# A change to a kernel

A Trainium2 kernel in raw Bass for eight cores. Each change is traced through the code before it is run; then its result is given, and at the end why.

## The inputs

From the reference program:

~~~python
kernel_name = 'mk_prb_d1_jaxref_1024_c77b11'
def setup_inputs(seed: int = 0):
    np.random.seed(seed)
    _w = jnp.asarray
    def _L0_attn_setup():
        import jax, jax.numpy as jnp
        import numpy as np
        B, T, D = (2, 2048, 1024)
        H, DK, DV, M = (4, 256, 256, 256)
        GATE_NORM = 8.0
        SCALE = 1.0
        EPS = 1e-05
        def _gsa(q, k, v, s, f, scale):
            Bb, Hh = (q.shape[1], q.shape[2])
            gk = jnp.exp(f)
            def step1(S, inp):
                qt, kt, st, gt = inp
                S = S * gt[..., None, :] + kt[..., :, None] * st[..., None, :]
                return (S, jnp.einsum('bhk,bhkm->bhm', qt * scale, S))
            S0k = jnp.zeros((Bb, Hh, DK, M), q.dtype)
            _, ok = jax.lax.scan(step1, S0k, (q, k, s, gk))
            qv = jax.nn.softmax(ok, axis=-1)
            def step2(S, inp):
                qt, st, vt, gt = inp
                S = S * gt[..., :, None] + st[..., :, None] * vt[..., None, :]
                return (S, jnp.einsum('bhm,bhmv->bhv', qt, S))
            S0v = jnp.zeros((Bb, Hh, M, DV), q.dtype)
            _, ov = jax.lax.scan(step2, S0v, (qv, s, v, gk))
            return ov
        key = jax.random.key(seed)
        ks = jax.random.split(key, 7)
        w = lambda k, shp: jax.random.normal(k, shp, dtype=jnp.float32) * 0.02
        return {'hidden_states': jax.random.normal(ks[0], (B, T, D), dtype=jnp.float32), 'Wq': w(ks[1], (H * DK, D)), 'Wk': w(ks[2], (H * DK, D)), 'Wv': w(ks[3], (H * DV, D)), 'Wf': w(ks[4], (H * M, D)), 'g_w': jnp.ones((H * DV,), dtype=jnp.float32), 'Wo': w(ks[5], (D, H * DV))}
    _L0_attn_in = _L0_attn_setup()
    def _L0_ffn_setup():
        import jax, jax.numpy as jnp
        import numpy as np
        HIDDEN = 1024
        INNER = 4096
        def _weight_quant(w):
            scale = 1.0 / jnp.clip(jnp.mean(jnp.abs(w)), 1e-05)
            wq = jnp.clip(jnp.round(w * scale), -1.0, 1.0) / scale
            return w + jax.lax.stop_gradient(wq - w)
        def _act_quant(x):
            scale = 127.0 / jnp.clip(jnp.max(jnp.abs(x), axis=-1, keepdims=True), 1e-05)
            xq = jnp.clip(jnp.round(x * scale), -128.0, 127.0) / scale
            return x + jax.lax.stop_gradient(xq - x)
        def _bitlinear(x, w):
            return jnp.einsum('bsi,oi->bso', _act_quant(x), _weight_quant(w))
        key = jax.random.key(seed)
        k0, k1, k2, k3 = jax.random.split(key, 4)
        x = jax.random.normal(k0, (4, 2048, HIDDEN), dtype=jnp.float32)
        w_gate = jax.random.normal(k1, (INNER, HIDDEN), dtype=jnp.float32) / np.sqrt(HIDDEN)
        w_up = jax.random.normal(k2, (INNER, HIDDEN), dtype=jnp.float32) / np.sqrt(HIDDEN)
        w_down = jax.random.normal(k3, (HIDDEN, INNER), dtype=jnp.float32) / np.sqrt(INNER)
        return {'x': x, 'w_gate': w_gate, 'w_up': w_up, 'w_down': w_down}
    _L0_ffn_in = _L0_ffn_setup()
    _d = {
        "L0_attn_hidden_states": _L0_attn_in["hidden_states"],
        "L0_attn_Wq": _L0_attn_in["Wq"],
        "L0_attn_Wk": _L0_attn_in["Wk"],
        "L0_attn_Wv": _L0_attn_in["Wv"],
        "L0_attn_Wf": _L0_attn_in["Wf"],
        "L0_attn_g_w": _L0_attn_in["g_w"],
        "L0_attn_Wo": _L0_attn_in["Wo"],
        "L0_ffn_w_gate": _L0_ffn_in["w_gate"],
        "L0_ffn_w_up": _L0_ffn_in["w_up"],
        "L0_ffn_w_down": _L0_ffn_in["w_down"],
    }
    _x0 = _d["L0_attn_hidden_states"]
    _d["L0_attn_hidden_states"] = jax.random.normal(jax.random.fold_in(jax.random.key(seed), 1), (4, 4096, 1024), dtype=_x0.dtype)
    del _x0
    return _d
~~~

## The kernel

This version passes the check below. Parts that the changes do not touch are left out, as marked.

~~~python
import numpy as np
from contextlib import ExitStack
import concourse.bass as bass
import concourse.mybir as mybir
from concourse.bass_utils import run_bass_kernel_spmd
F32 = mybir.dt.float32
F32R = mybir.dt.float32r
BF16 = mybir.dt.bfloat16
FP8 = mybir.dt.float8e4
F5 = float(np.float32(1e-5))
I8 = mybir.dt.int8
AF = mybir.ActivationFunctionType
# ... lines 13 to 17 left out
NP = 16
NO = 16
INNER = 4096
COMPUTE_SIGNALS = [
    "const_gp", "const_dv",
    "bn", "ln_stat", "ln_var", "ln_rstd", "ln_out", "xn_tr", "xnT",
# ... lines 24 to 31 stand in the diff
    "px", "xa", "gu_ps", "sg", "gu", "gmax", "gq", "q8", "qb_act", "qb_gp", "dn_ps", "ob",
# ... lines 33 to 45 left out
    def wait_ge(self, name, count):
        if count > self.seen.get(name, 0):
            self.seen[name] = count
            self.e.wait_ge(self.sems[name], count)
# ... lines 50 to 55 left out
        self.at = {}
# ... lines 57 to 107 left out
def hsl(h):
    return slice(h * 512, (h + 1) * 512)
def v3(ap, b):
    return ap.rearrange("p (b f) -> p b f", b=b)
def heads(ap, n, o):
    return ap.rearrange("p (h x) -> p h x", h=n)[:, :, o:o + 256]
def build_nc():
# ... lines 115 to 135 left out
    with es:
        S = {n: es.enter_context(nc.semaphore("s_" + n))
             for n in COMPUTE_SIGNALS + DMA_SIGNALS + TILE_FREE}
        cur = [16512]
        def at(name, cols, dt, off=None):
            size = {F32: 4, F32R: 4, BF16: 2, FP8: 1, I8: 1}[dt] * cols
            if off is None:
                off = cur[0]
                cur[0] += (size + 31) // 32 * 32
            return nc.alloc_sbuf_tensor_at(name, [128, cols], dt, offset=off).ap()
        identb = at("identb", 128, BF16)
        utb = at("utb", 128, BF16)
        UT = at("UT", 128, F32R)
        SL = at("SL", 128, F32R)
# ... lines 150 to 158 left out
        wsc = at("wsc", 12, F32)
# ... lines 160 to 166 stand in the diff
        assert cur[0] <= 16512 + 3936
# ... lines 168 to 175 left out
        wk = at("wk", 8192, BF16, W0 + 16384)
# ... lines 177 to 179 left out
        wo = at("wo", 8192, BF16, WO0)
# ... lines 181 to 190 left out
        STf = at("STf", 4096, F32, S0)
        S1b = at("S1b", 2048, BF16, S0 + 16384)
        S2b = at("S2b", 2048, BF16, S0 + 20480)
        bc = [X0]
        def bt_(name, cols, dt):
            size = {F32: 4, F32R: 4, BF16: 2, FP8: 1, I8: 1}[dt] * cols
            off = bc[0]
            bc[0] += size
            assert bc[0] <= X0 + 69632
            return at(name, cols, dt, off)
        b_e = [bt_("b_e%d" % i, 512, F32) for i in range(2)]
        b_sp = bt_("b_sp", 1024, F32R)
# ... lines 203 to 213 stand in the diff
        b_kt = bt_("b_kt", 2048, BF16)
        b_QT = bt_("b_QT", 1024, BF16)
        b_KV = bt_("b_KV", 2048, BF16)
        b_qT = bt_("b_qT", 1024, BF16)
        b_bt = bt_("b_bt", 512, BF16)
        b_oT = [bt_("b_oT%d" % i, 1024, BF16) for i in range(2)]
        b_wo = bt_("b_wo", 1024, F32)
# ... lines 221 to 231 left out
        ps = nc.alloc_psum_tensor("ps", [128, 4096], F32).ap()
        bank = [ps[:, i * 512:(i + 1) * 512] for i in range(8)]
# ... lines 234 to 272 left out
                q.wait_ge("tile_free%d" % (k % 4), k // 4 + 1)
# ... lines 274 to 282 stand in the diff
            def mm(out, lhsT, rhs, start, stop):
                return e.matmul(out=out, lhsT=lhsT, rhs=rhs, start=start, stop=stop,
                                skip_group_check=True)
# ... lines 286 to 321 left out
            def scale_sum(m, b):
                q.wait_ge("wtot", m + 1)
# ... lines 324 to 330 stand in the diff
            def a2_kv(n):
                half, i = n // NP, n % NP
                for w in range(2):
# ... lines 334 to 338 left out
                    elif r - 4 == 46:
# ... lines 340 to 347 left out
            def a2_sum(n):
                half, j = n // NP, n % NP
# ... lines 350 to 353 left out
                for g in range(4):
# ... lines 355 to 357 left out
                    if n == NP:
                        q.wait_ge("st_out", g + 1)
# ... lines 360 to 363 left out
            def proj(c, b, wt, h, name):
                q.wait_ge(*own_xT(c))
                for kc in range(8):
                    p = mm(bank[b], xnTb[c % 2][:, kc * 128:(kc + 1) * 128],
                           wt[:, kc * 1024 + h * 512:kc * 1024 + (h + 1) * 512],
                           kc == 0, kc == 7)
                p.then_inc(S[name])
            def F_(c, h):
# ... lines 372 to 402 stand in the diff
                           True, True)
                p.then_inc(S["dc_ps"])
# ... lines 405 to 417 stand in the diff
                        p = mm(b[:, j * 128:(j + 1) * 128],
                               wq[:, kc * 1024 + col:kc * 1024 + col + 128],
# ... lines 420 to 437 stand in the diff
                q.wait_ge("k", 2 * c + h + 1)
                if c == 0:
                    q.wait_ge("st_out", 8)
                else:
                    q.wait_ge("up", 8 * (c - 1) + (6, 7)[h])
                for j in range(4):
                    o = (2 * h + j // 2) * 512 + (j % 2) * 128
                    tr(b[:, j * 128:(j + 1) * 128], b_KV[:, o:o + 128])
                q.wait_ge("st", 2 * c + h + 1)
# ... lines 447 to 449 left out
                p.then_inc(S["kt_ps"])
            def AT_(c):
                q.wait_ge("kt", 2 * c + 2)
                q.wait_ge("q", 2 * c + 2)
                if c > 0:
                    q.wait_ge("up", 8 * c)
# ... lines 456 to 461 left out
            def ok_(c, g):
                q.wait_ge("at", c + 1)
                q.wait_ge("st", 2 * c + g + 1)
                if g == 0:
                    q.wait_ge("kt", 2 * c + 1)
                q.wait_ge("s1b", 2 * c + g + 1)
                for hh in range(2):
                    h = 2 * g + hh
                    o = bank[4 + g][:, hh * 256:(hh + 1) * 256]
                    mm(o, b_at[:, h * 128:(h + 1) * 128],
                       b_st[c % 2][:, h * 256:(h + 1) * 256], True, False)
                    for j in range(2):
                        p = mm(o, b_QT[:, h * 256 + j * 128:h * 256 + (j + 1) * 128],
                               S1b[:, h * 512 + j * 256:h * 512 + (j + 1) * 256],
                               False, j == 1)
# ... lines 477 to 483 stand in the diff
                        q.wait_ge("s1b", 2)
                    q.wait_ge("kt", 2 * c + 2)
                elif g == 1:
                    q.wait_ge("at", c + 1)
                elif g in (2, 7):
                    q.wait_ge("up", 8 * c + (1 if g == 2 else 5))
                elif g == 3:
                    q.wait_ge("qT", 2 * c + 1)
                elif g == 4:
                    q.wait_ge("qT", 2 * c + 2)
                elif g == 5:
# ... lines 495 to 501 stand in the diff
                if c == NO - 1:
# ... lines 503 to 506 left out
                elif g == 0:
                    q.wait_ge("ok", 2 * c + 1)
                else:
                    q.wait_ge("up", 8 * c + 2)
# ... lines 511 to 514 left out
            def BT_(c, g, b):
# ... lines 516 to 521 left out
                elif g == 0:
                    q.wait_ge("ok", 2 * c + 2)
                else:
                    q.wait_ge("up", 8 * c + 3)
                for hh in range(2):
                    h = 2 * g + hh
                    for j in range(2):
                        p = mm(bank[b][:, hh * 128:(hh + 1) * 128], stT_of(h, j),
                               b_qT[:, h * 256 + j * 128:h * 256 + (j + 1) * 128],
# ... lines 531 to 542 stand in the diff
                q.wait_ge("bt", 2 * c + g + 1)
                for hh in range(2):
                    h = 2 * g + hh
                    for vh in range(2):
                        o = bank[b][:, (hh * 2 + vh) * 128:(hh * 2 + vh + 1) * 128]
                        for j in range(2):
                            mm(o, S2b[:, h * 512 + j * 256 + vh * 128:
# ... lines 550 to 552 left out
                        p = mm(o, b_KV[:, h * 512 + 256 + vh * 128:h * 512 + 384 + vh * 128],
                               b_bt[:, h * 128:(h + 1) * 128], False, True)
# ... lines 555 to 561 stand in the diff
                    c = n // 2 - 1
                    if g == 0:
                        q.wait_ge("ov", 2 * c + 1)
                    else:
                        q.wait_ge("s1b", n)
                for h in (2 * g, 2 * g + 1):
                    for j in range(2):
                        for m in range(2):
                            o = (h % 2) * 512 + j * 256 + m * 128
                            w = h * 512 + m * 256 + j * 128
                            p = tr(bankb[b][:, o:o + 128], b_s1[:, w:w + 128])
                p.then_inc(S["s1_ps"])
            def gram(c):
                q.wait_ge("ov", 2 * c + 2)
                if c in (0, 7):
                    q.wait_ge("wscale", 3 if c == 0 else 5)
                o_ = b_oT[c % 2]
                for j in range(8):
# ... lines 580 to 594 stand in the diff
            def gu_(b, sl):
# ... lines 596 to 600 left out
                for m in range(2):
                    if b == 0:
                        if sl == 0:
                            q.wait_ge(("q", "v")[m], (32, 31)[m])
                        elif sl == 1:
                            q.wait_ge(("v", "kt")[m], 32)
                        else:
                            q.wait_ge(("sg", "gu")[m], sl - 1)
                    elif g == 2:
                        q.wait_ge(("ov", "bt")[m], (31, 32)[m])
# ... lines 611 to 618 left out
            def down(b):
                qT = qTs[b == NO - 1]
                for half in range(2):
                    if b == 0:
                        q.wait_ge(("qT", "wo")[half], 32)
                    else:
                        q.wait_ge("ob", 2 * (b - 1) + half + 1)
# ... lines 626 to 650 left out
# ... lines 651 to 662 stand in the diff
                s1_tr(h, (4, 6)[h])
            for s in range(NO - 1):
# ... lines 665 to 672 left out
# ... lines 673 to 691 stand in the diff
                K_(f, 0)
# ... lines 693 to 699 left out
                K_(f, 1)
# ... lines 701 to 714 left out
# ... lines 715 to 722 stand in the diff
# ... lines 723 to 728 left out
# ... lines 729 to 737 stand in the diff
# ... lines 738 to 744 left out
        def vector_program(e):
# ... lines 746 to 755 left out
            def stt(out, a, s, b, op0, op1, rev=False):
                return e.scalar_tensor_tensor(out=out, in0=a, scalar=s, in1=b, op0=op0,
                                              op1=op1, reverse0=rev)
            def ln_stats(n, dst):
                b = n % 2
                st = lnst[:, b * 12:b * 12 + 12]
                q.wait_ge(*x_landed(n))
                e.bn_stats(out=st[:, 0:6], in_=xin[b][:, 0:512]).then_inc(S["bn"])
                e.bn_stats(out=st[:, 6:12], in_=xin[b][:, 512:1024]).then_inc(S["bn"])
                q.wait_ge("bn", 2 * n + 2)
                e.bn_aggr(out=dst, in_=st).then_inc(S["ln_stat"])
            def ln_apply(n, dst, nb):
                q.wait_ge("ln_rstd", n + 1)
                ts(xnb[nb], xin[n % 2], dst[:, 0:1], ALU.subtract,
                   s2=dst[:, 1:2], op1=ALU.mult).then_inc(S["ln_out"])
# ... lines 771 to 788 left out
            def a_w(j):
                q.wait_ge("a_ds", j + 1)
                stt(wall[:, (15 - j) * 1024:(16 - j) * 1024], a_e0[1], 1.0, a_ds,
                    ALU.subtract, ALU.mult, rev=True).then_inc(S["a_w"])
            def bg(place):
                for what, k in plan.at.get(place, []):
# ... lines 795 to 805 left out
                    elif kind == "wo":
                        q.wait_ge("gw", 16)
                        q.wait_ge(*landed)
                        ts(wo[:, j * 1024:(j + 1) * 1024], stg[b], gwc[:, j:j + 1],
                           ALU.mult).then_inc(S["tile_free%d" % b])
# ... lines 811 to 823 left out
                    elif kind == "quant" and m < 2 and j == 8:
                        scale_out(m + 1, 7)
            def scale_out(m, b):
                q.wait_ge("wmm", m + 1)
                ts(wsc[:, m:m + 1], bank[b][:, 0:1], 512.0 / (INNER * D), ALU.mult,
# ... lines 829 to 847 stand in the diff
                cp(b_kt[:, h * 1024:(h + 1) * 1024], bankb[KT_BANK(c, h)]).then_inc(S["kt"])
            def s1_tr(n, b):
                q.wait_ge("s1_ps", n + 1)
# ... lines 851 to 854 left out
            def AT_(c):
# ... lines 856 to 858 left out
                tt(v3(b_at, 4), v3(bank[3], 4),
                   utb.unsqueeze(1).to_broadcast([128, 4, 128]), ALU.mult).then_inc(S["at"])
            def ok_(c, g):
                okv = b_ok[:, hsl(g)]
                q.wait_ge("ok_ps", 2 * c + g + 1)
                q.wait_ge("df", 2 * c + g + 1)
                q.wait_ge("qt", 2 * (c - 1) + g + 1)
                tt(okv, bank[4 + g], b_df[c % 2][:, hsl(g)], ALU.mult).then_inc(S["ok"])
# ... lines 867 to 870 left out
            def qt_(c, g):
# ... lines 872 to 877 left out
                for hh in range(2):
                    h = 2 * g + hh
                    w = slice(h * 256, (h + 1) * 256)
                    p = stt(b_qt[:, w], b_ok[:, w], rinv[:, h:h + 1], b_df[c % 2][:, w],
                            ALU.mult, ALU.mult)
                p.then_inc(S["qt"])
            def qT_(c, g, b):
                q.wait_ge("qT_ps", 2 * c + g + 1)
                q.wait_ge("ov_ps", 2 * (c - 1) + g + 1)
                cp(b_qT[:, hsl(g)], bankb[b][:, 0:512]).then_inc(S["qT"])
            def BT_(c, g, b):
                q.wait_ge("bt_ps", 2 * c + g + 1)
                q.wait_ge("ov_ps", 2 * (c - 1) + g + 1)
# ... lines 891 to 907 stand in the diff
                q.wait_ge("a0", 16 * c)
                q.wait_ge("rr", c)
                e.scalar_tensor_tensor(out=b_wo[:, 0:128], in0=bank[7][:, 0:128],
                                       scalar=1.0 / D, in1=identb, op0=ALU.mult,
                                       op1=ALU.mult, accum_out=ssq[:, 0:1]
                                       ).then_inc(S["ssq"])
            def prep_x(b):
# ... lines 915 to 926 left out
                tt(col[0], col[0], mean, ALU.subtract).then_inc(S["px"])
                q.wait_ge("px", n + 2)
                tt(col[1], mean, col[1], ALU.subtract).then_inc(S["px"])
# ... lines 930 to 932 left out
                ts(col[0], col[0], rstd, ALU.mult, s2=1e-5, op1=ALU.max).then_inc(S["px"])
# ... lines 934 to 936 left out
                ts(col[2], wsc[:, 0:1], col[0], ALU.mult, s2=1.0 / 127.0,
                   op1=ALU.mult).then_inc(S["px"])
                ts(col[3], wsc[:, 1:2], col[0], ALU.mult, s2=1.0 / 127.0,
                   op1=ALU.mult).then_inc(S["px"])
                q.wait_ge("px", n + 7)
                ts(col[1], col[1], rstd, ALU.mult, s2=127.0, op1=ALU.mult).then_inc(S["px"])
# ... lines 943 to 945 left out
                ts(x8, x, mean, ALU.subtract, s2=col[1], op1=ALU.mult).then_inc(S["px"])
# ... lines 947 to 965 left out
            def gu_quant(b):
# ... lines 967 to 980 left out
                ts(ccol[:, k + 13:k + 14], m, wsc[:, 2:3], ALU.mult, s2=1.0 / 127.0,
                   op1=ALU.mult).then_inc(S["gq"])
                q.wait_ge("gq", n + 3)
                ts(col0, col0, col3, ALU.mult, s2=127.0, op1=ALU.mult).then_inc(S["gq"])
                q.wait_ge("gq", n + 5)
                for i in range(4):
                    w = slice(i * 1024, (i + 1) * 1024)
                    q.wait_ge(("qb_act", "qb_gp")[i % 2], 2 * (b - 1) + i // 2 + 1)
                    ts(q8[:, w], gu[:, w], col0, ALU.mult).then_inc(S["q8"])
            def down(b):
                s = b % 2
                for half in range(2):
                    i = s * 2 + half
                    q.wait_ge("dn_ps", 2 * b + half + 1)
# ... lines 995 to 997 left out
                    stt(ob[i], bank[(5, 7)[half]], ccol[:, s * 20 + 13:s * 20 + 14],
                        xa[s][:, hsl(half)], ALU.mult, ALU.add).then_inc(S["ob"])
# ... lines 1000 to 1002 left out
            cp(SL, scr).then_inc(S["const_dv"])
            cp(ones2, onesf[:, 0:2]).then_inc(S["const_dv"])
            ts(scr2, scr, -1.0, ALU.mult, s2=1.0, op1=ALU.add).then_inc(S["const_dv"])
            q.wait_ge("const_dv", 3)
            cp(UT, scr2).then_inc(S["const_dv"])
# ... lines 1008 to 1028 left out
            for n in range(1, 2 * NP):
# ... lines 1030 to 1036 stand in the diff
            for h in range(2):
# ... lines 1038 to 1040 left out
            for s in range(NO - 1):
# ... lines 1042 to 1049 left out
                qt_(c, 0)
# ... lines 1051 to 1057 stand in the diff
                BT_(c, 0, 5)
                up_(c, 2)
                qT_(c, 1, 3)
# ... lines 1061 to 1067 stand in the diff
                    own_apply(s + 2)
# ... lines 1069 to 1118 left out
        def scalar_program(e):
            q = Waits(e, S)
            def act(out, in_, func, **kw):
                return e.activation(out=out, in_=in_, func=func, **kw)
# ... lines 1123 to 1126 left out
            def ln_rstd(n, dst):
# ... lines 1128 to 1132 left out
                act(dst[:, 1:2], lnv[:, b:b + 1], AF.Exp, scale=-0.5).then_inc(S["ln_rstd"])
# ... lines 1134 to 1138 left out
            def a_soft(i):
                q.wait_ge("a_f", i + 1)
                q.wait_ge("a_sp", i)
                act(a_e0[0], pairF[i % 2], AF.Exp, scale=-1.0).then_inc(S["a_e"])
# ... lines 1143 to 1146 left out
            def a_decay(j):
                q.wait_ge("a_sp", j + 1)
                q.wait_ge("a_w", j)
                act(a_e0[1], a_sp[j % 3], AF.Exp, scale=-0.125).then_inc(S["a_e1"])
                q.wait_ge("a_suf", j + 1)
                act(a_ds, pairS, AF.Exp, scale=-0.125).then_inc(S["a_ds"])
            def a2_kv(n):
                for w in range(2):
# ... lines 1155 to 1158 left out
                    act(heads(kv2[n % 2], 2, 256 * w), v3(bank[r % 4], 2),
                        AF.Silu).then_inc(S["kv"])
            def a2_out(half):
                q.wait_ge("st_sum", 16 * half + 16)
                q.wait_ge("a_w", 16)
                for g in range(4):
                    act(STf[:, (4 * half + g) * 512:(4 * half + g + 1) * 512], bank[4 + g],
                        AF.Copy).then_inc(S["st_out"])
            def bg(place):
                for what, k in plan.at.get(place, []):
# ... lines 1169 to 1177 left out
                    elif kind == "quant":
                        q.wait_ge("tile%d" % b, 16 * (k // 4 + 1))
                        q.wait_ge("wscale", 2 * m + 2)
                        act(stg[b], stg[b], AF.Copy,
                            scale=wsc[:, 4 + m:5 + m]).then_inc(S["scaled"])
# ... lines 1183 to 1210 stand in the diff
                    bank[7][:, 0:16].rearrange("p (j two) -> p j two", two=2)[:, :, 0],
                    AF.Exp, scale=-0.125).then_inc(S["dc"])
# ... lines 1213 to 1223 stand in the diff
                q.wait_ge("up_ps", 8 * (c - 1) + 4 * h + 4)
                q.wait_ge("ov_ps", 2 * (c - 1) + h + 1)
                act(heads(b_KV[:, h * 1024:(h + 1) * 1024], 2, 256), v3(bank[(1, 2)[h]], 2),
                    AF.Silu).then_inc(S["v"])
            def ok_(c, g):
                q.wait_ge("nmax", 2 * c + g + 1)
                q.wait_ge("rinv", 2 * (c - 1) + g + 1)
                for hh in range(2):
                    h = 2 * g + hh
                    okv = b_ok[:, h * 256:(h + 1) * 256]
                    p = act(okv, okv, AF.Exp, bias=nmax[:, h:h + 1],
                            accum_out=esum[:, h:h + 1])
                p.then_inc(S["ex"])
            def ov_(c, g, b):
                q.wait_ge("ov_ps", 2 * c + g + 1)
                q.wait_ge("wo_ps", 2 * (c - 1))
                act(b_oT[c % 2][:, hsl(g)], bank[b], AF.Silu).then_inc(S["ov"])
            def gram(c):
                q.wait_ge("ssq", c + 1)
                act(ssq[:, 1:2], ssq[:, 0:1], AF.Ln, bias=epsc).then_inc(S["rln"])
# ... lines 1244 to 1254 stand in the diff
                r = 2 * (sl if b == 0 else n - 8)
                ring = (0, 1, 2, 6) if b == 0 else (0, 1, 2, 6, 3, 4)
# ... lines 1257 to 1264 stand in the diff
                for i in (0, 2):
# ... lines 1266 to 1268 left out
                    act(qb[:, w], q8[:, w], AF.Copy).then_inc(S["qb_act"])
# ... lines 1270 to 1288 left out
            F_(0, 0)
# ... lines 1290 to 1303 stand in the diff
                bg(("P", 4 + h))
            for s in range(NO - 1):
# ... lines 1306 to 1311 left out
                ok_(c, 0)
# ... lines 1313 to 1327 stand in the diff
                bg((s, "k0"))
                ov_(c, 1, 7)
                bg((s, "ov1"))
                K_(f, 1)
# ... lines 1332 to 1340 left out
            c, w = NO - 1, NO - 2
# ... lines 1342 to 1350 stand in the diff
            gu_(0, 1)
            ov_(c, 1, 7)
            gu_(0, 2)
            exp_table()
# ... lines 1355 to 1363 stand in the diff
            gu_quant(0)
# ... lines 1365 to 1368 left out
        def gpsimd_program(e):
            q = Waits(e, S)
            def wf_piece(n):
                h, r = n // 4, n % 4
                e.dma_start(out=v3(wf, 8)[:, 2 * r:2 * r + 2, hsl(h)],
                            in_=ap_wf[r * 256:(r + 1) * 256, hsl(h)].rearrange(
                                "(k p) c -> p k c", p=128)).then_inc(S["mw%d" % n], 16)
            def mixer_weight(n, dst, src, kc):
                q.wait_ge("mw%d" % (n % 8), 16 * (n // 8))
# ... lines 1378 to 1404 stand in the diff
# ... lines 1405 to 1425 left out
            for i in range(NP):
                q.wait_ge("a_f", i + 1)
                if i < 8:
                    mixer_weight(8 + i, wk, ap_wk, i)
                else:
# ... lines 1431 to 1455 stand in the diff
                e.dma_start(out=wgu[:, sl * 8192:(sl + 1) * 8192],
# ... lines 1457 to 1459 left out
            q.wait_ge("s1_ps", 2 * NO)
# ... lines 1461 to 1469 left out
        def sync_program(e):
# ... lines 1471 to 1489 left out
            def tile_store(k):
# ... lines 1491 to 1493 left out
                src = stB[n % 4] if m == 2 else v3(stB[n % 4], 2)
                e.dma_start(out=tile_dst(m, j), in_=src).then_inc(S["store%d" % (n % 4)], 16)
# ... lines 1496 to 1502 left out
            def own_transpose(c):
                q.wait_ge("ln_out", NP + c + 1)
                q.wait_ge("v_ps", 2 * (c - 1))
                e.dma_start(out=v3(xnTb[c % 2], 8), in_=v3(xnb[0], 8),
                            transpose=True).then_inc(S["t%d" % (c % 2)], 16)
            def ffn_transpose(b):
                q.wait_ge("ln_out", 2 * NP + b + 1)
                if b < 2:
                    q.wait_ge("v_ps", 2 * (NO - 2 + b) + 2)
                else:
                    q.wait_ge("gu_ps", 16 * (b - 1))
                e.dma_start(out=v3(xnTb[b % 2], 8), in_=v3(xnb[0], 8),
                            transpose=True).then_inc(S["t%d" % (b % 2)], 16)
            def wo_store(c, half):
                q.wait_ge("wo", 2 * c + half + 1)
                e.dma_start(out=d_at[c * 128:(c + 1) * 128, hsl(half)],
                            in_=b_wo[:, hsl(half)]).then_inc(S["a%d" % half], 16)
            def xa_load(b):
# ... lines 1521 to 1528 stand in the diff
            def q_transposes(b):
                for i in range(4):
# ... lines 1531 to 1536 left out
                    e.dma_start(out=v3(qTs[b == NO - 1][:, w], 8), in_=v3(qb[:, w], 8),
                                transpose=True).then_inc(S["qT%d" % i], 16)
            def out_store(b):
                for half in range(2):
                    i = (b % 2) * 2 + half
                    q.wait_ge("ob", 2 * b + half + 1)
# ... lines 1543 to 1665 left out
~~~

## The check

Each version is built for the chip and then run in the instruction-level simulator with its race detector on. The run must end, and the outputs must be finite and agree with the reference within bounds. A version can fail by a data race, a semaphore race, a deadlock, NaN or inf, wrong values, a read of memory that it has not written, or a refusal by the build. The simulator fills memory that was never written with NaN and refuses most reads of bytes that still belong to an earlier tile. The race detector takes semaphore waits and drains, with what follows from them, as order. Queue order serves between TensorE's matmuls and transposes, except in the row-tile case below; on another engine it does not order a compute instruction's write after an earlier compute instruction's read, whatever the distance. It also counts as data races, when nothing orders them, two engines on one PSUM bank and 32-partition quadrant, reads included; two matmuls from different row tiles of one tiling mode into one bank and quadrant; and two Pool instructions in which different Q7 cores both read or both write the same 16 partitions, the cores being counted from each operand's start partition. A wait on an engine's compute instruction covers its earlier compute instructions. Most reads of SBUF or PSUM bytes last written under another tensor's name are refused, padding included.

## Change 1, to the kernel above

~~~diff
--- before.py
+++ after.py
@@ -24,8 +24,8 @@
     "a_f", "a_e", "a_sp", "a_suf", "a_e1", "a_ds", "a_w",
     "kv_ps", "kv", "st_sum", "st_out",
     "wtot", "wmm", "wscale", "scaled",
-    "f_ps", "f_e", "f_sp", "g_ps", "suf_ps", "dc_ps", "dc", "e1", "di", "df", "ds",
-    "st", "w", "q_ps", "q", "k_ps", "k", "v_ps", "v", "kt_ps", "kt",
+    "f_ps", "f_e", "f_sp", "g_ps", "dc_ps", "dc", "e1", "di", "df",
+    "st", "q_ps", "q", "k_ps", "k", "v_ps", "v", "kt_ps", "kt",
     "at_ps", "at", "ok_ps", "ok", "nmax", "ex", "rinv", "qt", "qT_ps", "qT",
     "bt_ps", "bt", "ov_ps", "ov", "up_ps", "up", "s1c", "s2c", "s1_ps", "s1b",
     "gram_ps", "ssq", "rln", "rr", "wo_ps", "wo",
@@ -160,7 +160,7 @@
         nmax = at("nmax", 4, F32)
         esum = at("esum", 4, F32)
         rinv = at("rinv", 4, F32)
-        dcol = at("dcol", 16, F32)
+        dcol = at("dcol", 24, F32)
         ssq = at("ssq", 4, F32)
         rrms = at("rrms", 2, F32)
         ccol = at("ccol", 40, F32)
@@ -203,11 +203,9 @@
         stB23 = [bt_("stB%d" % i, 1024, FP8) for i in (2, 3)]
         bc[0] += 2048
         b_di = [bt_("b_di%d" % i, 512, F32) for i in range(2)]
-        b_ds = [bt_("b_ds%d" % i, 512, F32) for i in range(2)]
         b_df = [bt_("b_df%d" % i, 1024, F32) for i in range(2)]
         b_s1 = bt_("b_s1", 2048, BF16)
         b_st = [bt_("b_st%d" % i, 1024, BF16) for i in range(2)]
-        b_w = [bt_("b_w%d" % i, 1024, BF16) for i in range(2)]
         b_ok = bt_("b_ok", 1024, F32)
         b_qt = bt_("b_qt", 1024, BF16)
         b_at = bt_("b_at", 512, BF16)
@@ -274,9 +272,10 @@
         def stored(q, upto):
             for i in range(4):
                 q.wait_ge("store%d" % i, 16 * (upto // 4))
+        def dec(c, g):
+            o = (c % 3) * 8 + g
+            return dcol[:, o:o + 1]
         KT_BANK = lambda c, h: (3, 5)[h] if c == 0 else (4, 6)[h]
-        Q_BANK = lambda c, h: (0, 2)[h] if c == 0 else (2, 0)[h]
-        K_BANK = lambda c, h: (1, 0)[h] if c == 0 else (0, 1)[h]
         UP_BANK = (6, 3, 6, 4, 3, 4, 6, 3)
         def tensor_program(e):
             q = Waits(e, S)
@@ -324,7 +323,7 @@
                 if m == 0:
                     q.wait_ge("kv", 43)
                 elif m == 1:
-                    q.wait_ge("ov", 2)
+                    q.wait_ge("st_out", 8)
                 else:
                     q.wait_ge("ov", 16)
                 mm(bank[b][:, 0:1], onesf, wsc[:, 8 + m:9 + m], True, True).then_inc(S["wmm"])
@@ -372,31 +371,27 @@
                 if c == 0:
                     q.wait_ge("kv", 64)
                 elif h == 0:
-                    q.wait_ge("q" if c > 1 else "k", 2 * c)
+                    q.wait_ge("q", 2 * c)
                 else:
                     q.wait_ge("v", 2 * c - 1)
                 proj(c, h, wf, h, "f_ps")
-            def GS_(c, h):
-                spv = b_sp[:, hsl(h)]
+            def G_(c, h):
                 q.wait_ge("f_sp", 2 * c + h + 1)
                 q.wait_ge("const_dv", 4)
                 if h == 0:
-                    q.wait_ge("v", 2 * c)
-                else:
-                    q.wait_ge("f_e", 2 * c + 2)
-                mm(bank[(2, 1)[h]], UT, spv, True, True).then_inc(S["g_ps"])
-                if h == 0:
                     q.wait_ge("f_e", 2 * c + 1)
-                else:
-                    q.wait_ge("df", 2 * c + 1)
-                mm(bank[(0, 2)[h]], SL, spv, True, True).then_inc(S["suf_ps"])
+                elif c == 1:
+                    q.wait_ge("v", 2)
+                else:
+                    q.wait_ge("wo", 2 * (c - 2) + 1)
+                mm(bank[(0, 2)[h]], UT, b_sp[:, hsl(h)], True, True).then_inc(S["g_ps"])
             def dc_(c):
                 if c == 0:
                     q.wait_ge("st_out", 8)
-                else:
-                    q.wait_ge("wo", 2 * (c - 1))
-                    if c == 1:
-                        q.wait_ge("dc", 1)
+                elif c == 1:
+                    q.wait_ge("dc", 1)
+                else:
+                    q.wait_ge("ssq", c - 1)
                 q.wait_ge("f_sp", 2 * c + 2)
                 for j in range(8):
                     p = mm(bank[7][:, 2 * j:2 * j + 2], b_sp[:, j * 128:(j + 1) * 128], ones2,
@@ -405,13 +400,11 @@
             def Q_(c, h):
                 q.wait_ge(*own_xT(c))
                 mixer_landed(q, 24, 8)
-                if c == 0:
-                    q.wait_ge("ds", (1, 2)[h])
-                elif h == 0:
-                    q.wait_ge("ds", 2 * c + 2)
+                if h == 0:
+                    q.wait_ge("df", 2 * c + 2)
                 else:
                     q.wait_ge("k", 2 * c + 1)
-                b = bank[Q_BANK(c, h)]
+                b = bank[(2, 0)[h]]
                 for j in range(4):
                     col = h * 512 + j * 128
                     for kc in range(8):
@@ -420,18 +413,18 @@
                                xnTb[c % 2][:, kc * 128:(kc + 1) * 128], kc == 0, kc == 7)
                 p.then_inc(S["q_ps"])
             def K_(c, h):
-                if c == 0:
-                    q.wait_ge(("df", "q")[h], (2, 1)[h])
-                elif h == 0:
-                    q.wait_ge("ds", 2 * c + 1)
-                else:
-                    q.wait_ge("df", 2 * c + 2)
-                proj(c, K_BANK(c, h), wk, h, "k_ps")
+                if h == 0:
+                    q.wait_ge("df", 2 * c + 1)
+                elif c < 2:
+                    q.wait_ge("f_e", 2 * c + 2)
+                else:
+                    q.wait_ge("wo", 2 * (c - 2) + 2)
+                proj(c, h, wk, h, "k_ps")
             def V_(c, h):
                 if h == 0:
-                    q.wait_ge("k", 2 * c + (1 if c == 0 else 2))
-                else:
-                    q.wait_ge("q", 2 * c + (2 if c == 0 else 1))
+                    q.wait_ge("k", 2 * c + 2)
+                else:
+                    q.wait_ge("q", 2 * c + 1)
                 proj(c, (1, 2)[h], wv, h, "v_ps")
             def KT_(c, h):
                 b = bankb[KT_BANK(c, h)]
@@ -477,7 +470,7 @@
                 p.then_inc(S["ok_ps"])
             def up_(c, g):
                 h = g // 4
-                q.wait_ge("w", 2 * c + h + 1)
+                q.wait_ge("st", 2 * c + h + 1)
                 q.wait_ge("v", 2 * c + h + 1)
                 if g == 0:
                     if c == 0:
@@ -495,7 +488,7 @@
                     q.wait_ge("up", 8 * c + 4)
                 else:
                     q.wait_ge("bt", 2 * c + 2)
-                mm(bank[UP_BANK[g]], b_w[c % 2][:, g * 128:(g + 1) * 128],
+                mm(bank[UP_BANK[g]], b_st[c % 2][:, g * 128:(g + 1) * 128],
                    b_KV[:, (g // 2) * 512:(g // 2 + 1) * 512], True, True).then_inc(S["up_ps"])
             def qT_(c, g, b):
                 q.wait_ge("qt", 2 * c + g + 1)
@@ -531,12 +524,14 @@
                                j == 0, j == 1)
                 p.then_inc(S["bt_ps"])
             def ov_(c, g, b):
-                q.wait_ge("s2c", 4 * c + 2 * g + 2)
+                q.wait_ge("s2c", 8 * c + 4 * g + 4)
                 q.wait_ge("qT", 2 * c + g + 1)
                 if g == 0:
                     q.wait_ge("bt" if c < NO - 1 else "qT", 2 * c + 1)
-                elif c < NO - 1:
+                elif c < NO - 2:
                     q.wait_ge("dc", c + 2)
+                elif c == NO - 2:
+                    q.wait_ge("ssq", c)
                 else:
                     q.wait_ge("wo", 2 * c)
                 q.wait_ge("v", 2 * c + g + 1)
@@ -555,7 +550,7 @@
                 p.then_inc(S["ov_ps"])
             def s1_tr(n, b):
                 g = n % 2
-                q.wait_ge("s1c", 4 * (n // 2) + 2 * g + 2)
+                q.wait_ge("s1c", 8 * (n // 2) + 4 * g + 4)
                 if n < 2:
                     q.wait_ge("st_out", 8)
                 else:
@@ -580,15 +575,15 @@
                     o = o_[:, j * 128:(j + 1) * 128]
                     p = mm(bank[7][:, 0:128], o, o, j == 0, j == 7)
                 p.then_inc(S["gram_ps"])
-            def Wo_(c, half):
-                if half == 0:
-                    q.wait_ge("ssq", c + 1)
-                else:
-                    q.wait_ge("wo", 2 * c + 1)
+            def Wo_(c, half, b):
+                if b == 7:
+                    q.wait_ge(("ssq", "wo")[half], (c + 1, 2 * c + 1)[half])
+                else:
+                    q.wait_ge(("v", "f_e")[half], 2 * (c + 2) + (0, 2)[half])
                 for i in range(4):
                     q.wait_ge("tile_free%d" % i, 2)
                 for j in range(8):
-                    p = mm(bank[7], b_oT[c % 2][:, j * 128:(j + 1) * 128],
+                    p = mm(bank[b], b_oT[c % 2][:, j * 128:(j + 1) * 128],
                            wo[:, j * 1024 + half * 512:j * 1024 + (half + 1) * 512],
                            j == 0, j == 7)
                 p.then_inc(S["wo_ps"])
@@ -651,12 +646,12 @@
             F_(0, 0)
             F_(0, 1)
             a2_sum(2 * NP - 1)
-            GS_(0, 0)
-            GS_(0, 1)
+            G_(0, 0)
+            G_(0, 1)
             dc_(0)
             for h in range(2):
+                K_(0, h)
                 Q_(0, h)
-                K_(0, h)
             for h in range(2):
                 KT_(0, h)
                 V_(0, h)
@@ -673,19 +668,19 @@
                 up_(c, 0)
                 F_(f, 1)
                 if w >= 0:
-                    Wo_(w, 0)
+                    Wo_(w, 0, 2)
+                    Wo_(w, 1, 1)
                 up_(c, 1)
-                GS_(f, 0)
+                G_(f, 0)
                 qT_(c, 0, 4)
-                if w >= 0:
-                    Wo_(w, 1)
                 bg((s, "wo1"))
                 BT_(c, 0, 5)
                 up_(c, 2)
                 qT_(c, 1, 3)
-                GS_(f, 1)
+                G_(f, 1)
                 up_(c, 3)
-                dc_(f)
+                if f < NO - 1:
+                    dc_(f)
                 ov_(c, 0, 5)
                 BT_(c, 1, 6)
                 up_(c, 4)
@@ -715,8 +710,8 @@
             gram(w)
             ok_(c, 0)
             ok_(c, 1)
-            Wo_(w, 0)
-            Wo_(w, 1)
+            Wo_(w, 0, 7)
+            Wo_(w, 1, 7)
             gu_(0, 0)
             qT_(c, 0, 3)
             BT_(c, 0, 4)
@@ -729,9 +724,9 @@
             gu_(0, 3)
             gram(c)
             gu_(0, 4)
-            Wo_(c, 0)
+            Wo_(c, 0, 7)
             gu_(0, 5)
-            Wo_(c, 1)
+            Wo_(c, 1, 7)
             gu_(0, 6)
             gu_(0, 7)
             for b in range(1, NO + 1):
@@ -829,19 +824,15 @@
                    s2=512.0 * F5, op1=ALU.max).then_inc(S["wscale"])
                 q.wait_ge("wscale", 2 * m + 1)
                 e.reciprocal(out=wsc[:, 4 + m:5 + m], in_=wsc[:, m:m + 1]).then_inc(S["wscale"])
-            def GS_(c, h):
+            def st_(c, h):
                 s = c % 2
                 q.wait_ge("di", 2 * c + h + 1)
                 if c >= 2:
                     q.wait_ge("ok_ps", 2 * (c - 2) + h + 1)
                     q.wait_ge("kt_ps", 2 * (c - 2) + h + 1)
+                    q.wait_ge("up_ps", 8 * (c - 2) + 4 * h + 4)
                 stt(b_st[s][:, hsl(h)], b_e[h], 1.0, b_di[h], ALU.subtract, ALU.mult,
                     rev=True).then_inc(S["st"])
-                q.wait_ge("ds", 2 * c + h + 1)
-                if c >= 2:
-                    q.wait_ge("up_ps", 8 * (c - 2) + 4 * h + 4)
-                stt(b_w[s][:, hsl(h)], b_e[h], 1.0, b_ds[h], ALU.subtract, ALU.mult,
-                    rev=True).then_inc(S["w"])
             def KT_(c, h):
                 q.wait_ge("kt_ps", 2 * c + h + 1)
                 q.wait_ge("bt_ps", 2 * (c - 1) + h + 1)
@@ -891,17 +882,16 @@
                 tt(v3(b_bt[:, g * 256:(g + 1) * 256], 2), v3(bank[b][:, 0:256], 2),
                    utb.unsqueeze(1).to_broadcast([128, 2, 128]), ALU.mult).then_inc(S["bt"])
             def up_(c, g):
-                h = g // 2
                 q.wait_ge("up_ps", 8 * c + g + 1)
-                q.wait_ge("dc", c + 1)
                 if c == 0:
                     q.wait_ge("st_out", g + 1)
                 else:
+                    q.wait_ge("dc", c)
                     q.wait_ge("up", 8 * (c - 1) + g + 1)
-                q.wait_ge("s1c", 4 * c + h + 1)
-                q.wait_ge("s2c", 4 * c + h + 1)
+                q.wait_ge("s1c", 8 * c + g + 1)
+                q.wait_ge("s2c", 8 * c + g + 1)
                 f = STf[:, g * 512:(g + 1) * 512]
-                stt(f, f, dcol[:, (c % 2) * 8 + g:(c % 2) * 8 + g + 1], bank[UP_BANK[g]],
+                stt(f, f, 1.0 if c == 0 else dec(c - 1, g), bank[UP_BANK[g]],
                     ALU.mult, ALU.add).then_inc(S["up"])
             def gram(c):
                 q.wait_ge("gram_ps", c + 1)
@@ -1030,7 +1020,7 @@
                 bg(("A2", n))
             bg(("P", 0))
             for h in range(2):
-                GS_(0, h)
+                st_(0, h)
             bg(("P", 1))
             bg(("P", 2))
             bg(("P", 3))
@@ -1051,7 +1041,7 @@
                 up_(c, 1)
                 qT_(c, 0, 4)
                 qt_(c, 1)
-                GS_(f, 0)
+                st_(f, 0)
                 bg((s, "wo1"))
                 if s + 2 < NO:
                     own_stats(s + 2)
@@ -1061,7 +1051,7 @@
                 up_(c, 3)
                 bg((s, "up3"))
                 BT_(c, 1, 6)
-                GS_(f, 1)
+                st_(f, 1)
                 up_(c, 4)
                 bg((s, "up4"))
                 if s + 2 < NO:
@@ -1183,28 +1173,25 @@
             def F_(c, h):
                 q.wait_ge("f_ps", 2 * c + h + 1)
                 q.wait_ge("kv_ps", 64)
-                q.wait_ge("w", 2 * (c - 1) + h + 1)
+                q.wait_ge("st", 2 * (c - 1) + h + 1)
                 act(b_e[h], bank[h], AF.Exp, scale=-1.0).then_inc(S["f_e"])
                 q.wait_ge("f_e", 2 * c + h + 1)
                 q.wait_ge("dc_ps", c)
                 q.wait_ge("e1", 2 * (c - 1) + h + 1)
                 act(b_sp[:, hsl(h)], b_e[h], AF.Ln, bias=1.0).then_inc(S["f_sp"])
-            def GS_(c, h):
+            def G_(c, h):
                 s = c % 2
                 q.wait_ge("f_sp", 2 * c + h + 1)
                 act(b_e[h], b_sp[:, hsl(h)], AF.Exp, scale=-0.125).then_inc(S["e1"])
                 q.wait_ge("g_ps", 2 * c + h + 1)
                 q.wait_ge("st", 2 * (c - 1) + h + 1)
-                g = bank[(2, 1)[h]]
+                g = bank[(0, 2)[h]]
                 act(b_di[h], g, AF.Exp, scale=0.125).then_inc(S["di"])
                 if c >= 2:
                     q.wait_ge("qt", 2 * (c - 2) + h + 1)
                 act(b_df[s][:, hsl(h)], g, AF.Exp, scale=-0.125).then_inc(S["df"])
-                q.wait_ge("suf_ps", 2 * c + h + 1)
-                q.wait_ge("w", 2 * (c - 1) + h + 1)
-                act(b_ds[h], bank[(0, 2)[h]], AF.Exp, scale=-0.125).then_inc(S["ds"])
             def dc_(c):
-                s = c % 2
+                s = c % 3
                 q.wait_ge("dc_ps", c + 1)
                 q.wait_ge("up", 8 * (c - 1))
                 act(dcol[:, s * 8:s * 8 + 8],
@@ -1213,11 +1200,11 @@
             def Q_(c, h):
                 q.wait_ge("q_ps", 2 * c + h + 1)
                 q.wait_ge("ok_ps", 2 * (c - 1) + h + 1)
-                act(b_QT[:, hsl(h)], bank[Q_BANK(c, h)], AF.Silu).then_inc(S["q"])
+                act(b_QT[:, hsl(h)], bank[(2, 0)[h]], AF.Silu).then_inc(S["q"])
             def K_(c, h):
                 q.wait_ge("k_ps", 2 * c + h + 1)
                 q.wait_ge("up_ps", 8 * (c - 1) + 4 * h + 4)
-                act(heads(b_KV[:, h * 1024:(h + 1) * 1024], 2, 0), v3(bank[K_BANK(c, h)], 2),
+                act(heads(b_KV[:, h * 1024:(h + 1) * 1024], 2, 0), v3(bank[h], 2),
                     AF.Silu).then_inc(S["k"])
             def V_(c, h):
                 q.wait_ge("v_ps", 2 * c + h + 1)
@@ -1244,11 +1231,11 @@
                 q.wait_ge("rln", c + 1)
                 q.wait_ge("wo", 2 * c)
                 act(rrms[:, 0:1], ssq[:, 1:2], AF.Exp, scale=-0.5).then_inc(S["rr"])
-            def Wo_(c, half):
+            def Wo_(c, half, b):
                 q.wait_ge("wo_ps", 2 * c + half + 1)
                 q.wait_ge("rr", c + 1)
                 q.wait_ge("a%d" % half, 16 * c)
-                act(b_wo[:, hsl(half)], bank[7], AF.Copy,
+                act(b_wo[:, hsl(half)], bank[b], AF.Copy,
                     scale=rrms[:, 0:1]).then_inc(S["wo"])
             def gu_(b, sl):
                 n = 8 * b + sl
@@ -1257,8 +1244,8 @@
                 q.wait_ge("gu_ps", 2 * n + 1)
                 q.wait_ge("gu", n - 1)
                 q.wait_ge("px", 11 * b + 9)
-                q.wait_ge("s1c", 64)
-                q.wait_ge("s2c", 64)
+                q.wait_ge("s1c", 128)
+                q.wait_ge("s2c", 128)
                 act(sg[sl % 2], bank[ring[r % len(ring)]], AF.Silu,
                     scale=ccol[:, (b % 2) * 20 + 2:(b % 2) * 20 + 3]).then_inc(S["sg"])
             def gu_quant(b):
@@ -1290,14 +1277,14 @@
             F_(0, 1)
             a2_out(1)
             bg(("P", 0))
-            GS_(0, 0)
-            GS_(0, 1)
+            G_(0, 0)
+            G_(0, 1)
             bg(("P", 1))
             dc_(0)
             silu_table()
             for h in range(2):
+                K_(0, h)
                 Q_(0, h)
-                K_(0, h)
                 bg(("P", 2 + h))
             for h in range(2):
                 V_(0, h)
@@ -1313,15 +1300,15 @@
                 ok_(c, 1)
                 F_(f, 1)
                 if w >= 0:
-                    Wo_(w, 0)
-                GS_(f, 0)
-                if w >= 0:
-                    Wo_(w, 1)
+                    Wo_(w, 0, 2)
+                    Wo_(w, 1, 1)
+                G_(f, 0)
                 bg((s, "wo1"))
                 if s + 2 < NO:
                     own_rstd(s + 2)
-                GS_(f, 1)
-                dc_(f)
+                G_(f, 1)
+                if f < NO - 1:
+                    dc_(f)
                 silu_table()
                 ov_(c, 0, 5)
                 K_(f, 0)
@@ -1342,9 +1329,9 @@
             exp_table()
             gram(w)
             ok_(c, 0)
-            Wo_(w, 0)
+            Wo_(w, 0, 7)
             ok_(c, 1)
-            Wo_(w, 1)
+            Wo_(w, 1, 7)
             silu_table()
             gu_(0, 0)
             ov_(c, 0, 3)
@@ -1355,9 +1342,9 @@
             gram(c)
             silu_table()
             gu_(0, 3)
-            Wo_(c, 0)
+            Wo_(c, 0, 7)
             gu_(0, 4)
-            Wo_(c, 1)
+            Wo_(c, 1, 7)
             gu_(0, 5)
             gu_(0, 6)
             gu_(0, 7)
@@ -1378,27 +1365,29 @@
                 e.dma_start(out=dst[:, kc * 1024:(kc + 1) * 1024],
                             in_=src[kc * 128:(kc + 1) * 128, :]
                             ).then_inc(S["mw%d" % (n % 8)], 16)
-            def s1_cast(n):
-                h = n % 4
-                if n < 4:
-                    q.wait_ge("st_out", 2 * h + 2)
+            def cast(out, c, g, o):
+                src = STf[:, g * 512 + o:g * 512 + o + 256]
+                if c == 0:
+                    return e.tensor_copy(out=out, in_=src)
+                return e.tensor_scalar(out=out, in0=src, scalar1=dec(c - 1, g), scalar2=1.0,
+                                       op0=ALU.mult, op1=ALU.mult)
+            def s1_cast(c, g):
+                if c == 0:
+                    q.wait_ge("st_out", g + 1)
                     q.wait_ge("st_sum", 32)
                 else:
-                    q.wait_ge("up", 8 * (n // 4 - 1) + 2 * h + 2)
-                    q.wait_ge("s1_ps", 2 * (n // 4 - 1) + h // 2 + 1)
-                e.tensor_copy(out=v3(b_s1[:, h * 512:(h + 1) * 512], 2),
-                              in_=heads(STf[:, h * 1024:(h + 1) * 1024], 2, 0)
-                              ).then_inc(S["s1c"])
-            def s2_cast(n):
-                h = n % 4
-                if n < 4:
-                    q.wait_ge("st_out", 2 * h + 2)
-                else:
-                    q.wait_ge("up", 8 * (n // 4 - 1) + 2 * h + 2)
-                    q.wait_ge("ov_ps", 2 * (n // 4 - 1) + h // 2 + 1)
-                e.tensor_copy(out=v3(S2b[:, h * 512:(h + 1) * 512], 2),
-                              in_=heads(STf[:, h * 1024:(h + 1) * 1024], 2, 256)
-                              ).then_inc(S["s2c"])
+                    q.wait_ge("dc", c)
+                    q.wait_ge("up", 8 * (c - 1) + g + 1)
+                    q.wait_ge("s1_ps", 2 * (c - 1) + g // 4 + 1)
+                cast(b_s1[:, g * 256:(g + 1) * 256], c, g, 0).then_inc(S["s1c"])
+            def s2_cast(c, g):
+                if c == 0:
+                    q.wait_ge("st_out", g + 1)
+                else:
+                    q.wait_ge("dc", c)
+                    q.wait_ge("up", 8 * (c - 1) + g + 1)
+                    q.wait_ge("ov_ps", 2 * (c - 1) + g // 4 + 1)
+                cast(S2b[:, g * 256:(g + 1) * 256], c, g, 256).then_inc(S["s2c"])
             def prep_xa(b):
                 s = b % 2
                 q.wait_ge("y%d" % s, 16 * (b // 2 + 1))
@@ -1431,25 +1420,21 @@
                     mixer_weight(8 + i, wv, ap_wv, i - 8)
             for n in range(1, 2 * NP):
                 if n == NP:
-                    s2_cast(0)
-                    s2_cast(1)
+                    for g in range(4):
+                        s2_cast(0, g)
                 if n <= NP and n % 2 == 0:
                     q.wait_ge("st_sum", n)
                     mixer_weight(24 + n // 2 - 1, wq, ap_wq, n // 2 - 1)
-            s2_cast(2)
-            s2_cast(3)
-            for h in range(4):
-                s1_cast(h)
-            for s in range(NO - 1):
-                n = 4 * (s + 1)
-                s1_cast(n)
-                s1_cast(n + 1)
-                s2_cast(n)
-                s2_cast(n + 1)
-                s1_cast(n + 2)
-                s1_cast(n + 3)
-                s2_cast(n + 2)
-                s2_cast(n + 3)
+            for g in range(4, 8):
+                s2_cast(0, g)
+            for g in range(8):
+                s1_cast(0, g)
+            for c in range(1, NO):
+                for half in range(2):
+                    for g in range(4 * half, 4 * half + 4):
+                        s1_cast(c, g)
+                    for g in range(4 * half, 4 * half + 4):
+                        s2_cast(c, g)
             q.wait_ge("v_ps", 2 * NO)
             stored(q, 64)
             for sl in range(8):
@@ -1521,8 +1506,8 @@
                 s = b % 2
                 q.wait_ge("a0", 16 * (b + 1))
                 q.wait_ge("a1", 16 * (b + 1))
-                q.wait_ge("s1c", 64)
-                q.wait_ge("s2c", 64)
+                q.wait_ge("s1c", 128)
+                q.wait_ge("s2c", 128)
                 q.wait_ge("ob", 2 * (b - 1))
                 e.dma_start(out=xa[s], in_=d_at[b * 128:(b + 1) * 128, :]
                             ).then_inc(S["y%d" % s], 16)
~~~

### Trace

1. Hunks in order.
- Signals: suf_ps, ds and w go.
- dcol: 16 to 24 columns.
- X0 layout: b_ds and b_w go.
- dec(c,g) reads slot c%3. Q_BANK and K_BANK go.
- scale_sum: for m == 1 the wait on ("ov", 2) becomes ("st_out", 8).
- F_, G_, dc_, Q_, K_, V_: new banks and waits.
- up_ on TensorE reads b_st.
- ov_, s1_tr: cast counts double. ov_ also gets an ssq branch.
- Wo_ takes a bank: 2 and 1 in the loop, 7 in the tail.
- dc_(15) is dropped.
- Vector: st_ replaces GS_, and up_ scales by dec(c-1,g).
- Scalar: F_ waits st; G_ drops ds; dc_ uses slot c%3.
- Pool: casts go per g and scale by dec(c-1,g).
- xa_load and scalar gu_: cast counts become 128.

2. Arithmetic. The old w used exp(-suffix), which equals di times the whole-chunk decay. The new state is U(c) = dec(c-1)·U(c-1) + update, and the true state is dec(c)·U(c). At c=0 the factor is 1.0. The casts of chunk c multiply U(c-1) by dec(c-1). The destinations g*256 in b_s1 and S2b equal the old h*512 + j*256. Values agree.

3. dcol slots. dc_(c) writes slot c%3; the previous occupant is dec(c-3), read by up_(c-2) and the casts of c-2. The writer waits `q.wait_ge("up", 8 * (c - 1))`, so up_(c-2,7) is done. Each up_ waits s1c and s2c at 8*c+g+1, so those casts are done too. For c=3 the wait is up 16, which covers chunk 1. Last trip: up_(14) and the casts of 15 read dec(13) and dec(14), and `dc` reaches 15 from dc_(0..14). The cast wait dc >= 15 is met. No overwrite is left open.

4. Cast counts. ov_(0,0) waits s2c 4 and ov_(0,1) waits 8. The Pool issues four s1 casts, then four s2 casts per half, giving 128 each over 16 chunks. b_s1 reuse waits s1_ps; S2b reuse waits ov_ps. up_ overwrites STf only after both casts of the same g. The Pool tensor_scalar takes fp32 SBUF, a [128,1] SBUF scalar and an immediate, with no PSUM operand. Legal.

5. Banks 0, 1, 2, middle trip f=5 (w=3, c=4).
- F_(5,0), bank 0: waits q 10, set by Q_(4,1).
- F_(5,1), bank 1: waits v 9.
- Wo_(3,0,2): waits v 10, the read of V_(4,1).
- Wo_(3,1,1): waits f_e 12, the read of F_(5,1).
- G_(5,0), bank 0: f_e 11. G_(5,1), bank 2: wo 7.
- K_(5,0), bank 0: df 11. K_(5,1), bank 1: wo 8.
- Q_(5,0), bank 2: df 12. Q_(5,1), bank 0: k 11.
- V_(5,0), bank 1: k 12. V_(5,1), bank 2: q 11.

Each wait names the engine reading the bank's previous contents.

6. First trips. At c=0, G_(0,1) asks wo >= -3, which emits nothing, but F_(0,0) already waited kv 64. K_(0,1) waits f_e 2. The order K0, Q0, K1, Q1 matches on both engines. At f=1, G_(1,1) waits v 2 and K_(1,1) waits f_e 4. These match the last readers.

7. Do the removed waits leave b_e, b_st or b_sp open? F_ writes b_e[h] after st of the previous chunk. st_ waits ok_ps, kt_ps and up_ps of chunk c-2 before rewriting b_st. b_sp is rewritten after dc_ps c, and dc_(c-1) follows both G_ matmuls on TensorE. Only dc_(15) is missing, and no F_(16) exists. Covered.

8. Bank 7 in the loop: gram(w), dc_(f), ov_(c,1). dc_(c) for c>=2 waits ssq c-1, which is gram(c-2). ov_(c,1) waits dc c+2. At c=14 there is no dc_(15), and it waits ssq 14, which is gram(13). gram(14) waits ov 30. In the tail, Wo_(14,0,7) waits ssq 15, Wo_(14,1,7) waits wo 29, and ov_(15,1,7) waits wo 30. These hold, leaving scale_sum as the other user of bank 7 in the loop.

9. scale_sum(1) and bank 7. The Vector side calls `scale_out(m + 1, 7)`, so bank 7 receives `mm(bank[b][:, 0:1], ...)`. Where does it stand on TensorE? gram(0) waits `wscale` 3, which needs scale_out(1), which needs wmm 2, so the matmul precedes gram(0). The earlier version waited ov 2 there and passed, so the matmul cannot precede ov_(0,1,7) in the in-order TensorE stream: Scalar's second ov needs that matmul. Unless hidden lines move, it stands after ov_(0,1,7) and before gram(0).

10. Does st_out 8 order it there? That count is reached before dc_(0), since dc_(0) waits it, so the new wait adds nothing. Bank 7 then holds ov_(0,1), read by Scalar in `act(b_oT[c % 2][:, hsl(g)], bank[b], AF.Silu)`. Could another wait stand in? V_(1,0) waits k 4, and Scalar's K_(1,1) follows ov_(0,1), so a place after V_(1,0) would be covered. The TensorE background call is in a left-out line. The m == 2 branch still waits ov 16, the same position one case later, and Scalar has `bg((s, "ov1"))` directly after ov_(c,1,7) and before K_(f,1). At that place neither k 4 nor dc 2 says the silu read is done. wtot 2 concerns weight sums; its producer is hidden.

11. Consequence at that place: TensorE writes column 0 of bank 7 while ScalarE may still read the bank in all four quadrants. The Trainium skill's PSUM page states that two engines on one bank and quadrant collide, reads included, and asks for a semaphore guard by bank. The removed ov 2 was that guard.

12. Layout. Old X0 sum is 69632 bytes; the new one is 61440. b_s1 moves from offset 28672 to 24576, and b_st now lies at 28672 to 32768. The Pool's later loads wait `s1_ps` 2*NO, which suggests reuse of the old b_s1 bytes; ok_(15) reads b_st after s1_tr. The later addresses and waits are left out, so this stays an unproved second risk of the same kind. dcol grows 32 bytes under an assert whose full sum is not printed.

13. Weighing. The decay rewrite and the new bank waits close. The weakest line is the m == 1 wait of scale_sum: it no longer names the reader of bank 7, and only a late hidden position would save it. The forecast is a race on PSUM bank 7 between that matmul and Scalar's read of ov_(0,1), with the shifted X0 buffers as a lesser race risk.

Verdict before the run: it fails with a data race (chance of passing: 36 in 100).

### Result

The version failed with a data race.

~~~text
PsumBankConflict: PSUM bank conflict (core 0): PE WRITE(ps) and the earlier Activation READ(ps) both use PSUM bank 7, partitions 0-31, and nothing orders them: the earlier instruction is Activation instruction #220 and engine PE is only synchronized with Activation instructions through #217.
Prior Instruction I-13547 : ACT Activation out=[dt.bfloat16@b_oT0_109_set+512:[[1024, 128], [1, 512]]] in=[dt.float32@ps_set+3584:[[4096, 128], [1, 512]], 0, 1, 0] func=ActivationFunctionType.Silu  update:S[s_ov]++1
Current Instruction I-1744 :  PE Matmult out=[dt.float32@ps_set+3584:[[4096, 128], [1, 1]]] in=[dt.float32@wsc_56_set+9:[[12, 128], [1, 1]], dt.float32@onesf_47_set:[[128, 128], [1, 128]]] start_tensor_calc=True stop_tensor_calc=True tile_size=(128, 128) tile_position=(0, 0)  update:S[s_wmm]++1
~~~

## Trying a fix

Steps 9 to 11 found this. PE's write is the matmul of `scale_sum(1)`: wsc+9 is column 8+m, ps+3584 is bank 7. Activation #220 is the silu of `ov_(0,1,7)`; PE is ordered only through #217. The m == 1 branch must again wait `("ov", 2)`.

~~~diff
--- before.py
+++ after.py
@@ -324,5 +324,5 @@
                     q.wait_ge("kv", 43)
                 elif m == 1:
-                    q.wait_ge("st_out", 8)
+                    q.wait_ge("ov", 2)
                 else:
                     q.wait_ge("ov", 16)
~~~

The second `ov` increment comes from the silu that reads bank 7, so the matmul starts after that read. `ov_(0,1,7)` needs only `dc` 2, which precedes it, and the version before the change ran with this wait, so a deadlock is unlikely. The new decay and bank waits closed in the trace. What remains is the shifted buffers above `b_di`, whose later users are left out; that is a modest risk. Chance of passing: 87 in 100.

The patched version passed the check.

The run confirms that `ov` 2 closes the race and that nothing hidden behind it fails the check; the patched version was not run on a chip. It cures the fault by restoring the order that the change removed; the rest of the change stays. The forecast's "needs only `dc` 2" is false: `ov_(0,1,7)` also waits for `s2c` 8, `qT` 2, `v` 2 and `bt` 2. No other printed place needs mending.

## Why change 1 failed

Two engines may not use one bank and quadrant unordered, reads included: the check says so, and so does the Trainium skill's PSUM page. Before the change, `ov` 2 supplied the order; `st_out` 8 had already been waited for in `dc_(0)`. On a chip, an overlap would raise `PSUM_COLLISION` with wrong data for the reader, and a matmul that ran before the read would replace column 0.

The trace in hindsight. The forecast before the run was right, by the true cause. Steps 9 to 11 decided it. Their placement rested on the left-out TensorE background call; the result settles that no wait ordered the matmul after the read.

Step 4 is false in "The Pool issues four s1 casts, then four s2 casts per half": at c = 0 it issues four s2, four more s2, then eight s1.

Step 12's layout doubt concerns addresses that are unchanged in the patched version, and the check found no fault there.

To carry over. When a wait before a matmul into a shared PSUM bank is swapped for another semaphore, check that the new count, or another wait before the matmul, still covers the other engines' earlier reads and writes in that bank and quadrant; a count already waited for earlier on the same queue adds no order.
